# Moving batch 2's state-space stage earlier in all the engine programs and giving it another PSUM bank

A Trainium2 kernel in raw Bass, reviewed for correctness before it was run.

## The reference

~~~python
import numpy as np
import jax
import jax.numpy as jnp
def _softmax(x, axis=-1):
    return jax.nn.softmax(x, axis=axis)
def _gelu(x):
    return jax.nn.gelu(x, approximate=True)
def _silu(x):
    return jax.nn.silu(x)
def _sigmoid(x):
    return jax.nn.sigmoid(x)
def _layernorm(x, axis=-1, eps=1e-05):
    m = jnp.mean(x, axis=axis, keepdims=True)
    v = jnp.var(x, axis=axis, keepdims=True)
    return (x - m) / jnp.sqrt(v + eps)
def _scatter_add(tgt, idx, src, axis=0):
    return tgt.at[idx].add(src)
def _segment_sum(src, seg, n):
    return jax.ops.segment_sum(src, seg, n)
kernel_name = 'mk_decoder_postln_d1_seqx_r8_6a964c'
def setup_inputs(seed: int=0):
    np.random.seed(seed)
    _w = jnp.asarray
    def _rec_inputs():
        import jax
        import jax.numpy as jnp
        _rk = jax.random.key(seed)
        x = -0.000125 + 0.9999 * jax.random.normal(jax.random.fold_in(_rk, 1), (4, 256, 256), jnp.float32)
        _lenS = 256 - jax.random.randint(jax.random.fold_in(_rk, 7), (4,), 0, max(1, 256 // 4) + 1, jnp.int32)
        _lenS2 = 256 - jax.random.randint(jax.random.fold_in(_rk, 8), (4,), 0, max(1, 256 // 4) + 1, jnp.int32)
        fside_BxS2xS2_0 = -3.05549e-07 + 0.0199987 * jax.random.normal(jax.random.fold_in(_rk, 11), (4, 256, 256), jnp.float32)
        _ctx_1024P = jax.random.normal(jax.random.fold_in(_rk, 12), (4, 16, 128), jnp.float32)
        _ctx_1024c = jax.random.dirichlet(jax.random.fold_in(_rk, 512), 0.3 * jnp.ones((16,), jnp.float32), (4, 256))
        _ctx_1024t = jnp.einsum('bsk,bkd->bsd', _ctx_1024c, _ctx_1024P)
        _ctx_1024t = _ctx_1024t * jax.lax.rsqrt(jnp.mean(jnp.square(_ctx_1024t)) + 1e-12) * 0.953939
        ctx_1024 = 6.82029e-06 + 0.0200006 * (_ctx_1024t + 0.3 * jax.random.normal(jax.random.fold_in(_rk, 612), (4, 256, 128), jnp.float32))
        return (x, fside_BxS2xS2_0, ctx_1024)
    x, fside_BxS2xS2_0, ctx_1024 = _rec_inputs()
    def _L0_attn_setup():
        import jax, jax.numpy as jnp
        import numpy as np
        EPS = 0.0001
        NEG_BIAS = 0.01
        key = jax.random.key(seed)
        ks = jax.random.split(key, 9)
        B, L, D_MODEL, HALF = (4, 512, 256, 32)
        return {'u': jax.random.normal(ks[0], (B, L, D_MODEL), dtype=jnp.float32), 'Lambda_unconstrained_re': jax.random.normal(ks[1], (HALF,), dtype=jnp.float32) * 0.1 - 1.0, 'Lambda_im': jax.random.normal(ks[2], (HALF,), dtype=jnp.float32) * 3.0, 'B_re': jax.random.normal(ks[3], (HALF, D_MODEL), dtype=jnp.float32) * 0.02, 'B_im': jax.random.normal(ks[4], (HALF, D_MODEL), dtype=jnp.float32) * 0.02, 'C_re': jax.random.normal(ks[5], (D_MODEL, HALF), dtype=jnp.float32) * 0.05, 'C_im': jax.random.normal(ks[6], (D_MODEL, HALF), dtype=jnp.float32) * 0.05, 'D': jax.random.normal(ks[7], (D_MODEL,), dtype=jnp.float32) * 0.1, 'log_Delta': jax.random.uniform(ks[8], (2 * HALF,), minval=-3.0, maxval=-1.0, dtype=jnp.float32)}
    _L0_attn_all = _L0_attn_setup()
    _L0_attn_in = {k: v for k, v in _L0_attn_all.items() if k in ('Lambda_unconstrained_re', 'Lambda_im', 'B_re', 'B_im', 'C_re', 'C_im', 'D', 'log_Delta')}
    del _L0_attn_all
    def _L0_xattn_setup():
        import jax, jax.numpy as jnp
        import numpy as np
        EPS = 1e-06
        QMAX = 127.0
        def _smooth_quant_linear(x, w):
            amax_x = jnp.max(jnp.abs(x), axis=0)
            amax_w = jnp.max(jnp.abs(w), axis=0)
            s = jnp.sqrt(jnp.maximum(amax_x, EPS) / jnp.maximum(amax_w, EPS))
            s = jnp.maximum(s, EPS)
            xs = x / s
            ws = w * s
            x_scale = jnp.maximum(jnp.max(jnp.abs(xs), axis=-1, keepdims=True), EPS) / QMAX
            w_scale = jnp.maximum(jnp.max(jnp.abs(ws), axis=-1, keepdims=True), EPS) / QMAX
            x_q = jnp.clip(jnp.round(xs / x_scale), -QMAX, QMAX)
            w_q = jnp.clip(jnp.round(ws / w_scale), -QMAX, QMAX)
            return x_q @ w_q.T * x_scale * w_scale.T
        def _expert_forward(xe, guw, dw):
            h = _smooth_quant_linear(xe, guw)
            gate, up = jnp.split(h, 2, axis=-1)
            a = jax.nn.silu(gate) * up
            return _smooth_quant_linear(a, dw)
        key = jax.random.key(seed)
        k1, k2, k3 = jax.random.split(key, 3)
        E, T, D, I = (8, 256, 256, 128)
        x = jax.random.normal(k1, (E, T, D), dtype=jnp.float32)
        gate_up_weight = jax.random.normal(k2, (E, 2 * I, D), dtype=jnp.float32) * 0.02
        down_weight = jax.random.normal(k3, (E, D, I), dtype=jnp.float32) * 0.02
        return {'x': x, 'gate_up_weight': gate_up_weight, 'down_weight': down_weight}
    _L0_xattn_all = _L0_xattn_setup()
    _L0_xattn_in = {k: v for k, v in _L0_xattn_all.items() if k in ()}
    del _L0_xattn_all
    def _L0_ffn_setup():
        import jax, jax.numpy as jnp
        import numpy as np
        from jax import lax
        TOP_K = 2
        NORM_TOPK = True
        W_SCALE = 0.02
        key = jax.random.key(seed)
        k1, k2, k3, k4 = jax.random.split(key, 4)
        B, S, D = (4, 256, 256)
        E, H = (8, 176)
        x = jax.random.normal(k1, (B, S, D), dtype=jnp.float32)
        gate_up_proj = jax.random.normal(k2, (E, 2 * H, D), dtype=jnp.float32) * W_SCALE
        down_proj = jax.random.normal(k3, (E, D, H), dtype=jnp.float32) * W_SCALE
        router_w = jax.random.normal(k4, (E, D), dtype=jnp.float32) * W_SCALE
        return {'x': x, 'gate_up_proj': gate_up_proj, 'down_proj': down_proj, 'router_w': router_w}
    _L0_ffn_all = _L0_ffn_setup()
    _L0_ffn_in = {k: v for k, v in _L0_ffn_all.items() if k in ('gate_up_proj', 'down_proj', 'router_w')}
    del _L0_ffn_all
    return {'x': x, 'fside_BxS2xS2_0': fside_BxS2xS2_0, 'ctx_1024': ctx_1024, 'L0_attn_Lambda_unconstrained_re': _L0_attn_in['Lambda_unconstrained_re'], 'L0_attn_Lambda_im': _L0_attn_in['Lambda_im'], 'L0_attn_B_re': _L0_attn_in['B_re'], 'L0_attn_B_im': _L0_attn_in['B_im'], 'L0_attn_C_re': _L0_attn_in['C_re'], 'L0_attn_C_im': _L0_attn_in['C_im'], 'L0_attn_D': _L0_attn_in['D'], 'L0_attn_log_Delta': _L0_attn_in['log_Delta'], 'L0_ffn_gate_up_proj': _L0_ffn_in['gate_up_proj'], 'L0_ffn_down_proj': _L0_ffn_in['down_proj'], 'L0_ffn_router_w': _L0_ffn_in['router_w']}
def reference(x, fside_BxS2xS2_0, ctx_1024, L0_attn_Lambda_unconstrained_re, L0_attn_Lambda_im, L0_attn_B_re, L0_attn_B_im, L0_attn_C_re, L0_attn_C_im, L0_attn_D, L0_attn_log_Delta, L0_ffn_gate_up_proj, L0_ffn_down_proj, L0_ffn_router_w):
    import jax
    import jax.numpy as jnp
    def _L0_attn_ref(u, Lambda_unconstrained_re, Lambda_im, B_re, B_im, C_re, C_im, D, log_Delta):
        import jax, jax.numpy as jnp
        import numpy as np
        EPS = 0.0001
        NEG_BIAS = 0.01
        half = Lambda_im.shape[0]
        lam_re = -(jax.nn.softplus(Lambda_unconstrained_re) + EPS + NEG_BIAS)
        Lam = lam_re + 1j * Lambda_im
        Delta = jnp.exp(log_Delta[:half])
        Lam_bar = jnp.exp(Lam * Delta)
        B_tilde = (B_re + 1j * B_im).astype(jnp.complex64)
        B_bar = ((Lam_bar - 1.0) / Lam)[:, None] * B_tilde
        Bu = jnp.einsum('bld,nd->bln', u.astype(jnp.complex64), B_bar)
        a = jnp.broadcast_to(Lam_bar, Bu.shape)
        def op(e1, e2):
            a1, b1 = e1
            a2, b2 = e2
            return (a1 * a2, a2 * b1 + b2)
        _, xs = jax.lax.associative_scan(op, (a, Bu), axis=1)
        C_tilde = (C_re + 1j * C_im).astype(jnp.complex64)
        y = 2.0 * jnp.real(jnp.einsum('bln,dn->bld', xs, C_tilde)) + D * u
        return y
    def _L0_xattn_ref(x, gate_up_weight, down_weight):
        import jax, jax.numpy as jnp
        import numpy as np
        EPS = 1e-06
        QMAX = 127.0
        def _smooth_quant_linear(x, w):
            amax_x = jnp.max(jnp.abs(x), axis=0)
            amax_w = jnp.max(jnp.abs(w), axis=0)
            s = jnp.sqrt(jnp.maximum(amax_x, EPS) / jnp.maximum(amax_w, EPS))
            s = jnp.maximum(s, EPS)
            xs = x / s
            ws = w * s
            x_scale = jnp.maximum(jnp.max(jnp.abs(xs), axis=-1, keepdims=True), EPS) / QMAX
            w_scale = jnp.maximum(jnp.max(jnp.abs(ws), axis=-1, keepdims=True), EPS) / QMAX
            x_q = jnp.clip(jnp.round(xs / x_scale), -QMAX, QMAX)
            w_q = jnp.clip(jnp.round(ws / w_scale), -QMAX, QMAX)
            return x_q @ w_q.T * x_scale * w_scale.T
        def _expert_forward(xe, guw, dw):
            h = _smooth_quant_linear(xe, guw)
            gate, up = jnp.split(h, 2, axis=-1)
            a = jax.nn.silu(gate) * up
            return _smooth_quant_linear(a, dw)
        return jax.vmap(_expert_forward)(x, gate_up_weight, down_weight)
    def _L0_ffn_ref(x, gate_up_proj, down_proj, router_w):
        import jax, jax.numpy as jnp
        import numpy as np
        from jax import lax
        TOP_K = 2
        NORM_TOPK = True
        W_SCALE = 0.02
        B, S, D = x.shape
        E = gate_up_proj.shape[0]
        h = x.reshape(-1, D)
        T = h.shape[0]
        logits = h @ router_w.T
        probs = jax.nn.softmax(logits.astype(jnp.float32), axis=-1)
        vals, idx = lax.top_k(probs, TOP_K)
        if NORM_TOPK:
            vals = vals / vals.sum(axis=-1, keepdims=True)
        combine = jnp.zeros((T, E), dtype=probs.dtype)
        combine = combine.at[jnp.arange(T)[:, None], idx].add(vals)
        def step(acc, per_expert):
            gup, dp, cw = per_expert
            gate, up = jnp.split(h @ gup.T, 2, axis=-1)
            y = jax.nn.silu(gate) * up @ dp.T
            return (acc + cw[:, None].astype(acc.dtype) * y, None)
        out, _ = lax.scan(step, jnp.zeros_like(h), (gate_up_proj, down_proj, combine.T))
        return out.reshape(B, S, D)
    x = _layernorm(x + _L0_attn_ref(x, L0_attn_Lambda_unconstrained_re, L0_attn_Lambda_im, L0_attn_B_re, L0_attn_B_im, L0_attn_C_re, L0_attn_C_im, L0_attn_D, L0_attn_log_Delta), axis=-1)
    x = _layernorm(x + _L0_xattn_ref(x, fside_BxS2xS2_0, ctx_1024), axis=-1)
    x = _layernorm(x + _L0_ffn_ref(x, L0_ffn_gate_up_proj, L0_ffn_down_proj, L0_ffn_router_w), axis=-1)
    return x
_drawn_inputs = setup_inputs
def setup_inputs(seed=0):
    import zlib
    import numpy as np
    out = dict(_drawn_inputs(seed))
    spreads = {}
    factors = {'fside_BxS2xS2_0': 5.538,
     'ctx_1024': 5.335,
     'L0_attn_Lambda_unconstrained_re': 7.752,
     'L0_ffn_gate_up_proj': 5.156,
     'L0_ffn_down_proj': 4.776,
     'L0_ffn_router_w': 5.467}
    for name, (base, spread) in spreads.items():
        noise = np.random.default_rng([zlib.crc32(name.encode()), seed]).standard_normal(out[name].shape)
        drawn = base * np.exp(spread * noise) if base else spread * noise
        out[name] = jnp.asarray(drawn.astype(out[name].dtype))
    for name, factor in factors.items():
        out[name] = (out[name] * factor).astype(out[name].dtype)
    return out
~~~

## The kernel before

This version passed the check below.

Parts that the change does not touch are left out, as marked.

~~~python
from contextlib import ExitStack
import math
import concourse.bass as bass
from concourse import mybir
F32 = mybir.dt.float32
F32R = mybir.dt.float32r
BF16 = mybir.dt.bfloat16
U32 = mybir.dt.uint32
ALU = mybir.AluOpType
ACT = mybir.ActivationFunctionType
AX = mybir.AxisListType
P = 128
B = 4
S = 256
D = 256
TT = S // P
DC = D // P
HALF = 32
G4 = 4
I2 = 128
E = 8
H = 176
GU = 2 * H
EH = E * H
HC = EH // P
GUW = E + E * GU
SLOTS = TT * E
BANKS = 3
GROUPS = [(0, 4), (4, 8), (8, HC)]
LAST_GROUPS = [(0, 4), (4, 8), (8, 9), (9, HC)]
NG = len(GROUPS)
LN_EPS = 1e-5
SSM_EPS = 1e-4
NEG_BIAS = 0.01
Q_EPS = 1e-6
QMAX = 127.0
ROUND = 1.5 * 2.0 ** 23
ROUND13 = 1.5 * 2.0 ** 10
EULER = math.e
TWO_PI = 6.2831850
HALF_PI = 1.57079625
assert EH % P == 0 and E + GU <= 512
SLOT_ORDER = [(0, 0), (1, 0)] + [(0, e) for e in range(1, E)] + [(1, e) for e in range(1, E)]
SLOT_OF = {te: k for k, te in enumerate(SLOT_ORDER)}
def groups(b, t):
    return LAST_GROUPS if (b, t) == (B - 1, TT - 1) else GROUPS
def experts_to(chunk):
    return -(-chunk * P // H)
def count_of(b, t, g):
    return (b * TT + t) * NG + g + 1
def halves(b):
    return 2 * (b + 1)
def bank_of(b, k):
    return (b * SLOTS + k) % BANKS
def decoder_block(nc, x, xT, wT, dwT, bT, c1, c2, params, d_rows, guT, dpT, out):
    with ExitStack() as ctx:
        def sb(name, shape, dt=F32):
            return ctx.enter_context(nc.sbuf_tensor(name, shape, dt))
        def sem(name):
            return ctx.enter_context(nc.semaphore(name))
        ps_gu = ctx.enter_context(nc.psum_tensor("ps_gu", [P, BANKS, 512], F32))
        ps_ab = ctx.enter_context(nc.psum_tensor("ps_ab", [P, 2, 512], F32))
        ps_s = ctx.enter_context(nc.psum_tensor("ps_s", [P, 512], F32))
        ps_tr = ctx.enter_context(nc.psum_tensor("ps_tr", [P, 512], F32))
        ps_out = ctx.enter_context(nc.psum_tensor("ps_out", [P, 512], F32))
        ps_a, ps_b = ps_ab[:, 0], ps_ab[:, 1]
        def pair(bank):
            return [bank[:, 0:S], bank[:, S:2 * S]]
        def split(bank):
            return bank[:, 0:2 * S].rearrange("p (c s) -> p c s", c=2)
        apart_ab = [ps_ab[:, i, 0:S] for i in range(2)]
        apart_gu = [ps_gu[:, 1 + i, 0:S] for i in range(2)]
        apart_x2 = [ps_b[:, 0:S], ps_gu[:, 2, 0:S]]
        ps_state = [ps_s[:], ps_gu[:, 0], ps_s[:], ps_s[:]]
        ps_y = [apart_ab] + [pair(ps_state[b]) for b in range(1, B)]
        ps_act = [ps_a[:, 0:S]] + [ps_b[:, 0:S]] * (B - 1)
        ps_dw = [ps_tr[:, 0:D]] + [ps_b[:, S:S + D]] * (B - 1)
        ps_ex = [apart_ab] + [pair(ps_b)] * (B - 1)
        ps_ex_both = [ps_ab[:, :, 0:D]] + [split(ps_b)] * (B - 1)
        ps_x = [apart_gu] + [pair(ps_s)] * (B - 1)
        ps_x_both = [ps_gu[:, 1:3, 0:S]] + [split(ps_s)] * (B - 1)
        ps_q = [apart_ab] + [pair(ps_s)] * (B - 1)
        ps_q_both = [ps_ab[:, :, 0:S]] + [split(ps_s)] * (B - 1)
        ps_w = [apart_gu, pair(ps_out)] + [pair(ps_a)] * (B - 2)
        ps_w_both = [ps_gu[:, 1:3, 0:S], split(ps_out)] + [split(ps_a)] * (B - 2)
        ps_rows2 = [ps_b[:, S:2 * S]] + [ps_a[:, 0:D]] * (B - 1)
        ps_x2 = [apart_x2] + [pair(ps_b)] * (B - 1)
        tokens = sb("tokens", [P, B, TT, D])
        u_feat = sb("u_feat", [P, B, DC, S])
        w_feat = sb("w_feat", [P, B, DC, 2 * I2])
        dw_feat = sb("dw_feat", [P, B, D])
        bt = sb("bt", [P, DC, P])
        c1_raw, c2_raw = sb("c1_raw", [P, D]), sb("c2_raw", [P, D])
        cw1, cw2 = sb("cw1", [P, D]), sb("cw2", [P, D])
        d_raw, diag = sb("d_raw", [P, DC, P]), sb("diag", [P, DC, P])
        par = sb("par", [P, 3])
        gu_raw = sb("gu_raw", [P, DC, GUW])
        gu_hi, gu_lo = sb("gu_hi", [P, DC, GUW], F32R), sb("gu_lo", [P, DC, GUW], F32R)
        dp_raw = sb("dp_raw", [P, HC, D])
        dp_hi, dp_lo = sb("dp_hi", [P, HC, D], F32R), sb("dp_lo", [P, HC, D], F32R)
        ident, ones = sb("ident", [P, P]), sb("ones", [P, P])
        times = sb("times", [P, S])
        expert_no = sb("expert_no", [P, E])
        minus_half, ln_eps = sb("minus_half", [P, TT]), sb("ln_eps", [P, TT])
        half = sb("half", [P, DC])
# ... lines 106 to 160 left out
        dve_chain, act_chain, pool_chain = sem("dve_chain"), sem("act_chain"), sem("pool_chain")
        p_done, z_ready, zc_ready, zs_ready, y_done, y_read, var1_ready, rstd1_ready, bias1_ready, x1_ready, x1T_done = (
            sem(n) for n in ("p_done", "z_ready", "zc_ready", "zs_ready", "y_done", "y_read", "var1_ready",
                             "rstd1_ready", "bias1_ready", "x1_ready", "x1T_done"))
        w_ready, dw_ready, xmax_ready, ratio_ready, inverse_ready, smooth_ready, xs_ready, ws_ready, xsT_done, wsT_done = (
            sem(n) for n in ("w_ready", "dw_ready", "xmax_ready", "ratio_ready", "inverse_ready", "smooth_ready",
                             "xs_ready", "ws_ready", "xsT_done", "wsT_done"))
        qsx_ready, qsw_ready, xqr_ready, wqr_ready, xqT_done, wqT_done, xq_ready, wq_ready = (
            sem(n) for n in ("qsx_ready", "qsw_ready", "xqr_ready", "wqr_ready", "xqT_done", "wqT_done", "xq_ready",
                             "wq_ready"))
        h_done, rows_done, rows_ready, gate_ready, up_ready, sgate_ready, act_ready, ratio2_ready, smooth2_ready = (
            sem(n) for n in ("h_done", "rows_done", "rows_ready", "gate_ready", "up_ready", "sgate_ready",
                             "act_ready", "ratio2_ready", "smooth2_ready"))
        as2_ready, dws2_ready, as2T_done, dws2T_done, qsc2_ready, aqr_ready, dqr_ready, aqT_done, dqT_done = (
# ... lines 175 to 195 left out
                sp.dma_start(dw_feat[:, b], dwT[b]).then_inc(l_dw[b], 16)
            def store(b, t):
                sp.wait_ge(y3_ready[t], b + 1)
                sp.dma_start(out[b, t * P:(t + 1) * P], y3[:, t]).then_inc(stored[t], 16)
            sp.dma_start(par[:], params).then_inc(l_par, 16)
            sp.dma_start(bt[:], bT.rearrange("(c p) m -> p c m", p=P)).then_inc(l_bt, 16)
            load_u(0)
            sp.dma_start(d_raw[:], d_rows.rearrange("p (c m) -> p c m", c=DC)).then_inc(l_d, 16)
            sp.dma_start(c1_raw[:], c1).then_inc(l_c, 16)
            sp.dma_start(c2_raw[:], c2).then_inc(l_c, 16)
            load_u(1)
            load_expert(0)
            load_u(2)
            load_u(3)
            sp.dma_start(gu_raw[:], guT.rearrange("(c p) m -> p c m", p=P)).then_inc(l_gu, 16)
            load_expert(1)
            sp.dma_start(dp_raw[:], dpT.rearrange("(c p) m -> p c m", p=P)).then_inc(l_dp, 16)
            load_expert(2)
            load_expert(3)
            for b in range(B):
                for t in range(TT):
                    store(b, t)
            for t in range(TT):
                sp.wait_ge(stored[t], 16 * B)
        @block.tensor
        def _(pe):
            def gate_up(b, k):
                t, e = SLOT_ORDER[k]
                if k == 0:
                    pe.wait_ge(x2hi_ready, halves(b))
                if b == 0 and k == 0:
                    pe.wait_ge(x1_ready, halves(1))
                if b == 0 and t == 0:
                    pe.wait_ge(gul_ready, DC * (e + 1))
                if b * SLOTS + k >= BANKS:
                    pe.wait_ge(hid_ready, b * SLOTS + k - BANKS + 1)
                lo = 0 if e == 0 else E
                tok, col = slice(t * P, (t + 1) * P), slice(lo + e * GU, E + (e + 1) * GU)
                dst = ps_gu[:, bank_of(b, k), lo:E + GU]
                for c in range(DC):
                    pe.matmul(dst, x2_hi[:, b % 2, c, tok], gu_hi[:, c, col], start=(c == 0), stop=False)
                    pe.matmul(dst, x2_hi[:, b % 2, c, tok], gu_lo[:, c, col], start=False, stop=False)
                if k == 0:
                    pe.wait_ge(x2lo_ready, halves(b))
                for c in range(DC):
                    last = pe.matmul(dst, x2_lo[:, b % 2, c, tok], gu_hi[:, c, col], start=False, stop=(c == DC - 1))
                last.then_inc(gu_done, 1)
            def hid_transpose(b, t, g):
                lo, hi = groups(b, t)[g]
                pe.wait_ge(hid_ready, b * SLOTS + SLOT_OF[t, experts_to(hi) - 1] + 1)
                if count_of(b, t, g) > 1:
                    pe.wait_ge(hid_lo_ready, count_of(b, t, g) - 1)
                for c in range(lo, hi):
                    last = pe.transpose(ps_tr[:, (c - lo) * P:(c - lo + 1) * P], hid[:, t, c * P:(c + 1) * P],
                                        ident[:])
                last.then_inc(hidT_done, 1)
            def down_first(b, t, g):
                lo, hi = groups(b, t)[g]
                pe.wait_ge(hid_hi_ready, count_of(b, t, g))
                if b == 0 and t == 0:
                    pe.wait_ge(dpl_ready, g + 1)
                if g == 0 and b * TT + t > 0:
                    pe.wait_ge(moe_read, b * TT + t)
                elif g == 0:
                    pe.wait_ge(wq_ready, halves(1))
                for c in range(lo, hi):
                    pe.matmul(ps_out[:, 0:D], hid_hi[:, c], dp_hi[:, c], start=(c == 0), stop=False)
                    pe.matmul(ps_out[:, 0:D], hid_hi[:, c], dp_lo[:, c], start=False, stop=False)
            def down_second(b, t, g):
                lo, hi = groups(b, t)[g]
                pe.wait_ge(hid_lo_ready, count_of(b, t, g))
                for c in range(lo, hi):
                    last = pe.matmul(ps_out[:, 0:D], hid_lo[:, c], dp_hi[:, c], start=False, stop=(c == HC - 1))
                if hi == HC:
                    last.then_inc(moe_done, 1)
            def transpose_blocks(dst, a, done):
                for c in range(2):
                    for r in range(2):
                        last = pe.transpose(dst[c][:, r * P:(r + 1) * P], a[:, r, c * P:(c + 1) * P], ident[:])
                last.then_inc(done, 1)
            def transpose_pair(dst, a, done):
                for i in range(2):
                    last = pe.transpose(dst[:, i * P:(i + 1) * P], a[i], ident[:])
                last.then_inc(done, 1)
            def row_broadcast(dst, columns, done):
                transpose_pair(dst, [columns[:, i:i + 1].broadcast_to([P, P]) for i in range(2)], done)
            def state_in(b):
                if b == 0:
                    pe.wait_ge(l_bt, 16)
                pe.wait_ge(l_uf[b], 16)
                if b > 1:
                    pe.wait_ge(rows_ready, b)
                for c in range(DC):
                    last = pe.matmul(ps_state[b][:, 0:S], bt[:, c], u_feat[:, b, c], start=(c == 0),
                                     stop=(c == DC - 1))
                last.then_inc(p_done, 1)
            def residual(b, t):
                for c in range(DC):
                    pe.matmul(ps_y[b][t][:, c * P:(c + 1) * P], u_feat[:, b, c, t * P:(t + 1) * P], diag[:, c],
                              start=(c == 0), stop=False)
            def residual_first(t):
                pe.wait_ge(l_uf[0], 16)
                pe.wait_ge(diag_ready, DC)
                residual(0, t)
            def state_out_c_first(t):
                pe.wait_ge(zc_ready, 1)
                pe.wait_ge(cw_ready, 1)
                pe.matmul(ps_y[0][t], zc[:, 0, t * P:(t + 1) * P], cw1[:], start=False, stop=False)
            def state_out_s_first(t):
                pe.wait_ge(zs_ready, 1)
                pe.wait_ge(cw_ready, 2)
                pe.matmul(ps_y[0][t], zs[:, 0, t * P:(t + 1) * P], cw2[:], start=False,
                          stop=True).then_inc(y_done, 1)
            def state_out(b, t):
                pe.wait_ge(zs_ready, b + 1)
                step = slice(t * P, (t + 1) * P)
                residual(b, t)
                pe.matmul(ps_y[b][t], zc[:, b % 2, step], cw1[:], start=False, stop=False)
                pe.matmul(ps_y[b][t], zs[:, b % 2, step], cw2[:], start=False, stop=True).then_inc(y_done, 1)
            def x1_transpose(b):
                pe.wait_ge(x1_ready, halves(b))
                if b == 1:
                    pe.wait_ge(rows_ready, 1)
                transpose_blocks(ps_x[b], tokens[:, b], x1T_done)
            def xs_transpose(b):
                pe.wait_ge(xs_ready, halves(b))
                transpose_blocks(ps_q[b], xs, xsT_done)
            def ws_transpose(b):
                pe.wait_ge(ws_ready, b + 1)
                if b == 0:
                    pe.wait_ge(xs_ready, halves(0))
                if b > 1:
                    pe.wait_ge(rows2_ready, b)
                transpose_blocks(ps_w[b], ws, wsT_done)
            def xq_transpose(b):
                pe.wait_ge(xqr_ready, halves(b))
                transpose_blocks(ps_q[b], xq_r, xqT_done)
            def wq_transpose(b):
                pe.wait_ge(wqr_ready, halves(b))
                transpose_blocks(ps_w[b], wq_r, wqT_done)
            def scale_broadcast(b):
                pe.wait_ge(qsx_ready, b + 1)
                if b > 0:
                    pe.wait_ge(xq_ready, halves(b))
                row_broadcast(ps_s, qsc, rows_done)
            def expert_in(b):
                pe.wait_ge(xq_ready, halves(b))
                pe.wait_ge(wq_ready, halves(b))
                if b > 0:
                    pe.wait_ge(x2lo_ready, halves(b - 1))
                for h in range(2):
                    for c in range(DC):
                        last = pe.matmul(ps_b[:, h * S:(h + 1) * S], wq[:, c, h * I2:(h + 1) * I2], xq[:, c],
                                         start=(c == 0), stop=(c == DC - 1))
# ... lines 350 to 377 left out
            def x2_transpose(b):
                pe.wait_ge(x2_ready, halves(b))
                transpose_blocks(ps_x2[b], x2[:, b % 2], x2T_done)
            def keep_busy(n):
                for _ in range(n):
                    pe.matmul(ps_gu[:, 2, 0:P], ones[:], ones[:], start=True, stop=True)
            pe.wait_ge(ones_ready, 1)
            keep_busy(10)
            state_in(0)
            state_in(1)
            residual_first(0)
            residual_first(1)
            state_out_c_first(0)
            state_out_c_first(1)
            state_out_s_first(0)
            state_out_s_first(1)
            keep_busy(8)
            x1_transpose(0)
            xs_transpose(0)
            ws_transpose(0)
            scale_broadcast(0)
            xq_transpose(0)
            wq_transpose(0)
            state_out(1, 0)
            state_out(1, 1)
            expert_in(0)
            x1_transpose(1)
            as2_transpose(0)
            dws2_transpose(0)
            aq_transpose(0)
            dq_transpose(0)
            scale2_broadcast(0)
            expert_out(0)
            xs_transpose(1)
            ws_transpose(1)
            x2_transpose(0)
            gate_up(0, 0)
            xq_transpose(1)
            wq_transpose(1)
            gate_up(0, 1)
            scale_broadcast(1)
            gate_up(0, 2)
            gate_up(0, 3)
            expert_in(1)
            state_in(2)
            gate_up(0, 4)
            gate_up(0, 5)
            state_out(2, 0)
            state_out(2, 1)
            hid_transpose(0, 0, 0)
            gate_up(0, 6)
            as2_transpose(1)
            dws2_transpose(1)
            gate_up(0, 7)
            x1_transpose(2)
            gate_up(0, 8)
            aq_transpose(1)
            dq_transpose(1)
            hid_transpose(0, 0, 1)
            gate_up(0, 9)
            scale2_broadcast(1)
            expert_out(1)
            down_first(0, 0, 0)
            down_second(0, 0, 0)
            gate_up(0, 10)
            hid_transpose(0, 0, 2)
            xs_transpose(2)
            ws_transpose(2)
            gate_up(0, 11)
            down_first(0, 0, 1)
            down_second(0, 0, 1)
            gate_up(0, 12)
            gate_up(0, 13)
            xq_transpose(2)
            wq_transpose(2)
            down_first(0, 0, 2)
            down_second(0, 0, 2)
            hid_transpose(0, 1, 0)
            gate_up(0, 14)
            scale_broadcast(2)
# ... lines 458 to 471 left out
            gate_up(1, 3)
            state_in(3)
            gate_up(1, 4)
            gate_up(1, 5)
            state_out(3, 0)
            state_out(3, 1)
            hid_transpose(1, 0, 0)
            gate_up(1, 6)
# ... lines 480 to 598 left out
        def _(act):
# ... lines 600 to 638 left out
            def silu(b, k):
                act.wait_ge(gu_done, b * SLOTS + k + 1)
                if k < TT:
                    act.wait_ge(gap_ready, b + 1)
                act.activation(sil[:, bank_of(b, k)], ps_gu[:, bank_of(b, k), E:E + H],
                               ACT.Silu).then_inc(sil_ready, 1)
            def hid_hi_copy(b, t, g):
                lo, hi = groups(b, t)[g]
                act.wait_ge(hidT_done, count_of(b, t, g))
                act.activation(hid_hi[:, lo:hi], ps_tr[:, 0:(hi - lo) * P].rearrange("p (c m) -> p c m", m=P),
                               ACT.Copy).then_inc(hid_hi_ready, 1)
            def x1_norm(b, t):
                act.wait_ge(bias1_ready, (b + 1) * TT - t)
                act.activation(tokens[:, b, t], ps_y[b][t], ACT.Identity, scale=rs1[:, b, 1, t:t + 1],
                               bias=rs1[:, b, 3, t:t + 1]).then_inc(x1_ready, 1)
            def smooth_x(b, c):
                act.wait_ge(inverse_ready, b + 1)
# ... lines 656 to 679 left out
            def rows_copy(b):
                act.wait_ge(rows_done, b + 1)
                act.activation(scale_rows[:], ps_s[:, 0:S], ACT.Copy).then_inc(rows_ready, 1)
            def expert_silu(b):
                act.wait_ge(gate_ready, b + 1)
# ... lines 685 to 732 left out
            act.preload_act_table_set("silu_and_others")
            step_angles()
            phase_size()
            phase_table()
            cosines()
            sines()
            x1_norm(0, 1)
            gate_up_hi(0)
            smooth_x(0, 0)
            smooth_w(0)
            gate_up_hi(1)
            quant_x(0, 0)
            quant_w(0, 0)
            unround_first(xq[:, 0], apart_ab[0], xqT_done, xq_ready)
            rows_copy(0)
            unround_first(wq[:, 0], apart_gu[0], wqT_done, wq_ready)
            x1_norm(1, 0)
            x1_norm(1, 1)
            expert_silu(0)
            gate_up_hi(2)
            gate_up_hi(3)
            smooth2_w(0)
            gate_up_hi(4)
            quant_a(0)
            unround_a(0)
            rows2_copy(0)
            smooth_x(1, 0)
            smooth_x(1, 1)
            smooth_w(1)
            gate_up_hi(5)
            x2_norm(0, 1)
            quant_x(1, 0)
            quant_x(1, 1)
            x2_hi_first(0)
            x2_hi_first(1)
            quant_w(1, 0)
            quant_w(1, 1)
            unround_x(1)
            unround_w(1)
            gate_up_hi(6)
            gate_up_hi(7)
            gap_tanh(0)
            silu(0, 0)
            silu(0, 1)
            rows_copy(1)
            silu(0, 2)
            down_hi(0)
            down_hi(1)
            down_hi(2)
            silu(0, 3)
            expert_silu(1)
            silu(0, 4)
            silu(0, 5)
            smooth2_w(1)
            silu(0, 6)
            hid_hi_copy(0, 0, 0)
            x1_norm(2, 0)
            x1_norm(2, 1)
            silu(0, 7)
            quant_a(1)
            quant_d(1)
            silu(0, 8)
            unround_both(1)
            rows2_copy(1)
            silu(0, 9)
            smooth_x(2, 0)
            smooth_x(2, 1)
            smooth_w(2)
            hid_hi_copy(0, 0, 1)
            silu(0, 10)
            silu(0, 11)
            quant_x(2, 0)
            quant_x(2, 1)
            quant_w(2, 0)
            quant_w(2, 1)
            hid_hi_copy(0, 0, 2)
            silu(0, 12)
            x2_norm(1, 0)
            x2_norm(1, 1)
            silu(0, 13)
            unround_x(2)
            unround_w(2)
            silu(0, 14)
            hid_hi_copy(0, 1, 0)
            rows_copy(2)
            silu(0, 15)
            x2_hi_copy(1)
            hid_hi_copy(0, 1, 1)
            moe_norm(0, 0)
# ... lines 822 to 832 left out
            hid_hi_copy(1, 0, 0)
            x1_norm(3, 0)
            x1_norm(3, 1)
            silu(1, 7)
            moe_norm(0, 1)
# ... lines 838 to 929 left out
        def _(pool):
# ... lines 931 to 976 left out
            def rstd_biased(rs, mv, rstd_ready, bias_ready, n):
# ... lines 978 to 980 left out
                for t in reversed(range(TT)):
                    pool.tensor_scalar(rs[:, 3, t:t + 1], mv[:, t, 0:1], rs[:, 1, t:t + 1], -1.0, ALU.mult,
                                       ALU.mult).then_inc(bias_ready, 1)
            def rstd1(b):
                pool.wait_ge(var1_ready, b + 1)
                rstd_biased(rs1[:, b], mv1[:, b], rstd1_ready, bias1_ready, b + 1)
# ... lines 987 to 1006 left out
                pool.wait_ge(var3_ready, b * TT + t + 1)
                column3 = [rs3[:, t, i:i + 1] for i in range(4)]
                then(pool.tensor_tensor(column3[0], mv3[:, t, 1:2], ln_eps[:, 0:1], ALU.add))
                then(pool.tensor_tensor(column3[1], column3[0], minus_half[:, 0:1], ALU.pow))
                pool.tensor_scalar(column3[3], mv3[:, t, 0:1], column3[1], -1.0, ALU.mult, ALU.mult).then_inc(rstd3_ready, 1)
            def rstd3_last():
                pool.wait_ge(var3_ready, B * TT)
                then(pool.tensor_tensor(rs3[:, 1, 0:1], mv3[:, 1, 1:2], ln_eps[:, 0:1], ALU.add))
                pool.tensor_tensor(rs3[:, 1, 1:2], rs3[:, 1, 0:1], minus_half[:, 0:1], ALU.pow).then_inc(rstd3_ready, 1)
            constants()
            step_size()
            identity()
            decay_of_step()
            small_constants()
            factors()
            output_weights(0)
            output_weights(1)
            rstd1(0)
            gate_up_lo(0, 0)
            smoothing(0)
            gate_up_lo(0, 1)
            gate_up_lo(1, 0)
            gate_up_lo(1, 1)
            rstd1(1)
            gate_up_lo(2, 0)
            gate_up_lo(2, 1)
            smoothing2(0)
            gate_up_lo(3, 0)
            gate_up_lo(3, 1)
            smoothing(1)
            gate_up_lo(4, 0)
            rstd2(0)
            gate_up_lo(4, 1)
            gate_up_lo(5, 0)
            gate_up_lo(5, 1)
            gate_up_lo(6, 0)
            gate_up_lo(6, 1)
            gate_up_lo(7, 0)
            gate_up_lo(7, 1)
            down_lo(0)
            down_lo(1)
            down_lo(2)
            smoothing2(1)
            rstd1(2)
            smoothing(2)
            rstd2(1)
            rstd3(0, 0)
            smoothing2(2)
            rstd1(3)
            rstd3(0, 1)
            smoothing(3)
            rstd2(2)
            rstd3(1, 0)
            smoothing2(3)
            rstd3(1, 1)
            rstd2(3)
            rstd3(2, 0)
            rstd3(2, 1)
            rstd3(3, 0)
            rstd3_last()
        @block.vector
        def _(dve):
            steps = [0]
            def then(ins):
                steps[0] += 1
                ins.then_inc(dve_chain, 1)
                dve.wait_ge(dve_chain, steps[0])
            def column(i):
                return sv[:, i:i + 1]
            def constants():
                half_turn = HALF * 2
                dve.memset(half_pi[:], HALF_PI)
                dve.memset(round_bias[:], ROUND)
                dve.memset(unround_bias[:], -ROUND)
                dve.memset(signs[0:half_turn, 0:1], -1.0)
# ... lines 1082 to 1138 left out
            def weight_max2(b):
# ... lines 1140 to 1143 left out
                dve.reciprocal(rec_w[:, b, col], amax_w[:, b, col]).then_inc(dw_ready, 1)
            def state_scan(b):
                dve.wait_ge(p_done, b + 1)
                if b == 0:
                    dve.wait_ge(table_ready, 1)
                    dve.wait_ge(decay_ready, 1)
                v, z = ps_state[b][:, S:2 * S], ps_state[b][:, 0:S]
                then(dve.tensor_tensor(v, z, table[:], ALU.mult))
                dve.tensor_tensor_scan(z, sv[:, 7:8].broadcast_to([P, S]), v, 0.0, ALU.mult,
                                       ALU.add).then_inc(z_ready, 1)
            def state_turn_c(b):
                dve.wait_ge(z_ready, b + 1)
                if b >= 2:
                    dve.wait_ge(y_done, (b - 1) * TT)
                if b == 0:
                    dve.wait_ge(trig_ready, 1)
                dve.tensor_tensor(zc[:, b % 2], ps_state[b][:, 0:S], cos_t[:], ALU.mult).then_inc(zc_ready, 1)
            def state_turn_s(b):
                dve.wait_ge(z_ready, b + 1)
                if b >= 2:
                    dve.wait_ge(y_done, (b - 1) * TT)
                if b == 0:
                    dve.wait_ge(trig_ready, 2)
                dve.tensor_tensor(zs[:, b % 2], ps_state[b][:, 0:S], sin_t[:], ALU.mult).then_inc(zs_ready, 1)
            def state_statistics(b, t):
                dve.wait_ge(y_done, t + 1 if b == 0 else (b + 1) * TT)
                dve.bn_stats(st1[:, b, t], ps_y[b][t]).then_inc(y_read, 1)
            def state_aggregate(b):
                dve.wait_ge(y_read, (b + 1) * TT)
                for t in range(TT):
                    last = dve.bn_aggr(mv1[:, b, t], st1[:, b, t])
                last.then_inc(var1_ready, 1)
            def x1_norm_first():
                dve.wait_ge(rstd1_ready, 1)
                dve.tensor_scalar(tokens[:, 0, 0], ps_y[0][0], mv1[:, 0, 0, 0:1], rs1[:, 0, 1, 0:1], ALU.subtract,
                                  ALU.mult).then_inc(x1_ready, 1)
            def x_max(b):
                dve.wait_ge(x1T_done, b + 1)
# ... lines 1182 to 1220 left out
            def gate_scale(b):
                dve.wait_ge(h_done, b + 1)
                dve.wait_ge(rows_ready, b + 1)
                dve.scalar_tensor_tensor(gate[:], ps_b[:, 0:S], qsc[:, 2:3], scale_rows[:], ALU.mult,
                                         ALU.mult).then_inc(gate_ready, 1)
            def up_scale(b):
                dve.wait_ge(h_done, b + 1)
                dve.wait_ge(rows_ready, b + 1)
                dve.scalar_tensor_tensor(ps_b[:, S:2 * S], ps_b[:, S:2 * S], qsc[:, 3:4], scale_rows[:], ALU.mult,
                                         ALU.mult).then_inc(up_ready, 1)
# ... lines 1231 to 1288 left out
            def x2_lo_sub(b):
                dve.wait_ge(x2hi_ready, halves(b))
                dve.tensor_tensor(x2_lo[:, b % 2], split(ps_b), x2_hi[:, b % 2], ALU.subtract).then_inc(x2lo_ready, DC)
            def route_gap(b):
                for t in range(TT):
                    dve.wait_ge(gu_done, b * SLOTS + t + 1)
                    last = dve.tensor_copy(logits[:, t], ps_gu[:, bank_of(b, t), 0:E])
                then(last)
                for t in range(TT):
# ... lines 1298 to 1320 left out
            def hidden(b, k):
# ... lines 1322 to 1328 left out
                dve.scalar_tensor_tensor(hid[:, t, e * H:(e + 1) * H], sil[:, n], combine[:, t, e:e + 1],
                                         ps_gu[:, n, E + H:E + GU], ALU.mult, ALU.mult).then_inc(hid_ready, 1)
            def hid_lo_sub(b, t, g):
                lo, hi = groups(b, t)[g]
# ... lines 1333 to 1352 left out
            residual_weights(1)
            state_scan(0)
            state_turn_c(0)
            state_turn_s(0)
            output_weights(0)
            output_weights(1)
            weight_max2(0)
            state_statistics(0, 0)
            state_statistics(0, 1)
            state_aggregate(0)
            weight_max(0)
            x1_norm_first()
            state_scan(1)
            x_max(0)
            smooth_ratio(0)
            state_turn_c(1)
            state_turn_s(1)
            smooth_inverse(0)
            smooth_x_first()
            quant_scales_x(0)
            quant_x_first()
            quant_scales_w(0)
            quant_w_first()
            unround_first(xq[:, 1], apart_ab[1], xqT_done, xq_ready)
            unround_first(wq[:, 1], apart_gu[1], wqT_done, wq_ready)
            state_statistics(1, 0)
            state_statistics(1, 1)
            state_aggregate(1)
            gate_scale(0)
            up_scale(0)
            weight_max(1)
            expert_act(0)
            act_ratio(0)
            x_max(1)
            smooth2_a(0)
            smooth_ratio(1)
            smooth_inverse(1)
            quant_scales2(0)
            quant_d_first()
            weight_max2(1)
            unround_first(dq, ps_dw[0], dqT_done, dq_ready)
            expert_sum(0)
            expert_statistics(0)
            quant_scales_x(1)
            x2_norm_first()
            quant_scales_w(1)
            x2_lo_first(0)
            x2_lo_first(1)
            route_gap(0)
            route_hot(0)
            route_shares(0)
            hidden(0, 0)
            hidden(0, 1)
            hidden(0, 2)
            hidden(0, 3)
            gate_scale(1)
            up_scale(1)
            hidden(0, 4)
            expert_act(1)
            act_ratio(1)
            state_scan(2)
            state_turn_c(2)
            state_turn_s(2)
            hidden(0, 5)
            smooth2_a(1)
            weight_max(2)
            weight_max2(2)
            hidden(0, 6)
            state_statistics(2, 0)
            state_statistics(2, 1)
            state_aggregate(2)
            hidden(0, 7)
            quant_scales2(1)
            hid_lo_sub(0, 0, 0)
            hidden(0, 8)
            x_max(2)
            smooth_ratio(2)
            smooth_inverse(2)
            hidden(0, 9)
            hid_lo_sub(0, 0, 1)
            hidden(0, 10)
            expert_sum(1)
            expert_statistics(1)
            quant_scales_x(2)
            quant_scales_w(2)
            hidden(0, 11)
            hid_lo_sub(0, 0, 2)
            hidden(0, 12)
            hidden(0, 13)
            hidden(0, 14)
            moe_add(0, 0)
            moe_statistics(0, 0)
            hid_lo_sub(0, 1, 0)
            hidden(0, 15)
            x2_lo_sub(1)
            hid_lo_sub(0, 1, 1)
            route_gap(1)
            route_hot(1)
            route_shares(1)
            hidden(1, 0)
            hidden(1, 1)
            hid_lo_sub(0, 1, 2)
# ... lines 1455 to 1460 left out
            act_ratio(2)
            state_scan(3)
            state_turn_c(3)
            state_turn_s(3)
            hidden(1, 5)
            smooth2_a(2)
# ... lines 1467 to 1470 left out
            hidden(1, 6)
            state_statistics(3, 0)
            state_statistics(3, 1)
            state_aggregate(3)
            hidden(1, 7)
            quant_scales2(2)
# ... lines 1477 to 1571 left out
def kernel(x, fside_BxS2xS2_0, ctx_1024, L0_attn_Lambda_unconstrained_re, L0_attn_Lambda_im, L0_attn_B_re,
# ... lines 1573 to 1583 left out
    arrays = {
# ... lines 1585 to 1591 left out
        "params": np.tile(rows, (G4, 1)),
        "d_rows": np.tile(np.asarray(L0_attn_D)[None, :], (P, 1)),
# ... lines 1594 to 1598 left out
    for name, a in arrays.items():
        a = np.ascontiguousarray(a)
        ins[f"in_{name}"] = a
        args[name] = nc.dram_tensor(f"in_{name}", a.shape, mybir.dt.from_np(a.dtype), kind="ExternalInput").ap()
    args["out"] = nc.dram_tensor("out", (B, S, D), F32, kind="ExternalOutput").ap()
# ... lines 1604 to 1607 left out
~~~

## The change

The change starts the recurrence of batch 2 before batch 0's gate/up matmuls, so that its scan, rotation, output projection and first layer norm fill time in the expert phase of batch 0. To free `ps_s`, `ps_state[2]` moves to `ps_gu[:, 0]`, which batch 1 has released once its x1 rows are normalised and which the gate/up slots do not yet use. The waits follow the bank: `state_in(2)` waits for batch 1's x1, the first `gate_up` waits for batch 2's x1, and `x1_transpose(2)` now waits for the scale rows that last used `ps_s`. The calls on TensorE, ScalarE, GpSimd and VectorE are moved to match.

~~~diff
--- before.py
+++ after.py
@@ -70,9 +70,9 @@
             return bank[:, 0:2 * S].rearrange("p (c s) -> p c s", c=2)
         apart_ab = [ps_ab[:, i, 0:S] for i in range(2)]
         apart_gu = [ps_gu[:, 1 + i, 0:S] for i in range(2)]
         apart_x2 = [ps_b[:, 0:S], ps_gu[:, 2, 0:S]]
-        ps_state = [ps_s[:], ps_gu[:, 0], ps_s[:], ps_s[:]]
+        ps_state = [ps_s[:], ps_gu[:, 0], ps_gu[:, 0], ps_s[:]]
         ps_y = [apart_ab] + [pair(ps_state[b]) for b in range(1, B)]
         ps_act = [ps_a[:, 0:S]] + [ps_b[:, 0:S]] * (B - 1)
         ps_dw = [ps_tr[:, 0:D]] + [ps_b[:, S:S + D]] * (B - 1)
         ps_ex = [apart_ab] + [pair(ps_b)] * (B - 1)
@@ -223,9 +223,9 @@
                 t, e = SLOT_ORDER[k]
                 if k == 0:
                     pe.wait_ge(x2hi_ready, halves(b))
                 if b == 0 and k == 0:
-                    pe.wait_ge(x1_ready, halves(1))
+                    pe.wait_ge(x1_ready, halves(2))
                 if b == 0 and t == 0:
                     pe.wait_ge(gul_ready, DC * (e + 1))
                 if b * SLOTS + k >= BANKS:
                     pe.wait_ge(hid_ready, b * SLOTS + k - BANKS + 1)
@@ -282,9 +282,11 @@
             def state_in(b):
                 if b == 0:
                     pe.wait_ge(l_bt, 16)
                 pe.wait_ge(l_uf[b], 16)
-                if b > 1:
+                if b == 2:
+                    pe.wait_ge(x1_ready, halves(1))
+                if b == 3:
                     pe.wait_ge(rows_ready, b)
                 for c in range(DC):
                     last = pe.matmul(ps_state[b][:, 0:S], bt[:, c], u_feat[:, b, c], start=(c == 0),
                                      stop=(c == DC - 1))
@@ -313,10 +315,10 @@
                 pe.matmul(ps_y[b][t], zc[:, b % 2, step], cw1[:], start=False, stop=False)
                 pe.matmul(ps_y[b][t], zs[:, b % 2, step], cw2[:], start=False, stop=True).then_inc(y_done, 1)
             def x1_transpose(b):
                 pe.wait_ge(x1_ready, halves(b))
-                if b == 1:
-                    pe.wait_ge(rows_ready, 1)
+                if b in (1, 2):
+                    pe.wait_ge(rows_ready, b)
                 transpose_blocks(ps_x[b], tokens[:, b], x1T_done)
             def xs_transpose(b):
                 pe.wait_ge(xs_ready, halves(b))
                 transpose_blocks(ps_q[b], xs, xsT_done)
@@ -409,8 +411,11 @@
             scale2_broadcast(0)
             expert_out(0)
             xs_transpose(1)
             ws_transpose(1)
+            state_in(2)
+            state_out(2, 0)
+            state_out(2, 1)
             x2_transpose(0)
             gate_up(0, 0)
             xq_transpose(1)
             wq_transpose(1)
@@ -418,13 +423,10 @@
             scale_broadcast(1)
             gate_up(0, 2)
             gate_up(0, 3)
             expert_in(1)
-            state_in(2)
             gate_up(0, 4)
             gate_up(0, 5)
-            state_out(2, 0)
-            state_out(2, 1)
             hid_transpose(0, 0, 0)
             gate_up(0, 6)
             as2_transpose(1)
             dws2_transpose(1)
@@ -760,8 +762,10 @@
             smooth_x(1, 1)
             smooth_w(1)
             gate_up_hi(5)
             x2_norm(0, 1)
+            x1_norm(2, 0)
+            x1_norm(2, 1)
             quant_x(1, 0)
             quant_x(1, 1)
             x2_hi_first(0)
             x2_hi_first(1)
@@ -785,10 +789,8 @@
             silu(0, 5)
             smooth2_w(1)
             silu(0, 6)
             hid_hi_copy(0, 0, 0)
-            x1_norm(2, 0)
-            x1_norm(2, 1)
             silu(0, 7)
             quant_a(1)
             quant_d(1)
             silu(0, 8)
@@ -1034,8 +1036,9 @@
             gate_up_lo(3, 0)
             gate_up_lo(3, 1)
             smoothing(1)
             gate_up_lo(4, 0)
+            rstd1(2)
             rstd2(0)
             gate_up_lo(4, 1)
             gate_up_lo(5, 0)
             gate_up_lo(5, 1)
@@ -1046,9 +1049,8 @@
             down_lo(0)
             down_lo(1)
             down_lo(2)
             smoothing2(1)
-            rstd1(2)
             smoothing(2)
             rstd2(1)
             rstd3(0, 0)
             smoothing2(2)
@@ -1386,12 +1388,18 @@
             x_max(1)
             smooth2_a(0)
             smooth_ratio(1)
             smooth_inverse(1)
+            state_scan(2)
+            state_turn_c(2)
+            state_turn_s(2)
             quant_scales2(0)
             quant_d_first()
             weight_max2(1)
             unround_first(dq, ps_dw[0], dqT_done, dq_ready)
+            state_statistics(2, 0)
+            state_statistics(2, 1)
+            state_aggregate(2)
             expert_sum(0)
             expert_statistics(0)
             quant_scales_x(1)
             x2_norm_first()
@@ -1409,19 +1417,13 @@
             up_scale(1)
             hidden(0, 4)
             expert_act(1)
             act_ratio(1)
-            state_scan(2)
-            state_turn_c(2)
-            state_turn_s(2)
             hidden(0, 5)
             smooth2_a(1)
             weight_max(2)
             weight_max2(2)
             hidden(0, 6)
-            state_statistics(2, 0)
-            state_statistics(2, 1)
-            state_aggregate(2)
             hidden(0, 7)
             quant_scales2(1)
             hid_lo_sub(0, 0, 0)
             hidden(0, 8)
~~~

## The check

The check is the build for the chip, then a run in the instruction-level simulator with its race detector on. The run must end, and the outputs must be finite and agree with the reference within bounds. The ways it can end:

A. it passes
B. a data race: two accesses to the same memory (SBUF, PSUM or DRAM) that nothing orders, a PSUM bank conflict among them
C. a semaphore race: a wait that different increments can meet, or an increment or clear that is not ordered with a wait and can change what the wait sees
D. deadlock or hang: instructions wait on each other for ever, whether the build finds the cycle, the simulator stops, or the run times out
E. NaN or inf turns up in an output or on the way
F. wrong values: finite, but they differ from the reference by more than the check allows
G. a read of memory that was never written or still holds another tile's data, or an access out of bounds
H. the build refuses the kernel: no space, an operand or instruction that the hardware rules do not allow, or a check of the builder such as low-precision accumulation
I. the chip stops the program with an error

## The review, before the run

Every engine here runs its block in program order, so a moved call carries its wait in front of everything listed after it. The four new orders therefore have to be compared with one another.

**PSUM bank `ps_gu[:, 0]`.**
- Batch 1's last reader is `x1_norm(1, *)`. `state_in(2)` waits on `x1_ready >= halves(1)`, which is 4. The increments are `x1_norm_first`, `x1_norm(0, 1)` and two from `x1_norm(1, *)`, so 4 means batch 1 has been read.
- DVE's reads of batch 1 in `state_statistics(1, *)` precede those norms through `y_read`, `var1_ready` and `bias1_ready`.
- On leaving, `gate_up(0, 0)` writes bank 0 and waits on `x1_ready >= halves(2)`, which is 6, so batch 2's norms have read it. Safe.

**PSUM bank `ps_s`.** `x1_transpose(2)` waits on `rows_ready >= 2`, after `rows_copy(1)` has read the bank. `state_in(3)` keeps `rows_ready >= 3`. Safe.

**`zc`/`zs` slot 0.** `state_turn_c(2)` and `state_turn_s(2)` wait on `y_done >= 2`, so batch 0's projections have read the slot. Safe.

**`x1_norm(2, *)` and `rstd1(2)`.** The norms need `bias1_ready` at 6 and 5, and `rstd1(2)` needs `var1_ready >= 3`. Calls keep batch order, so the counts still identify the right batch. `rs1` and `mv1` are indexed by batch. Safe as counts.

**Shapes and numerics.** `pair(ps_state[2])` gives two 256-column halves of one bank, as for batch 1. The first residual matmul clears the bank's bits for that half, and the two halves run one after the other. Arithmetic is unchanged.

**Cross-engine order: the least trusted place.** The new VectorE order is:

`smooth_inverse(1)`, `state_scan(2)`, `state_turn_c(2)`, `state_turn_s(2)`, `quant_scales2(0)`, `quant_d_first()`, `weight_max2(1)`, `unround_first(dq, ps_dw[0], dqT_done, dq_ready)`.

`state_scan(2)` opens with `dve.wait_ge(p_done, b + 1)`, that is `p_done >= 3`. The visible source of `p_done` is one increment per `state_in`. After `state_in(0)` and `state_in(1)` it stands at 2, so the third must come from `state_in(2)`.

On TensorE the order is:

`as2_transpose(0)`, `dws2_transpose(0)`, `aq_transpose(0)`, `dq_transpose(0)`, `scale2_broadcast(0)`, `expert_out(0)`, `xs_transpose(1)`, `ws_transpose(1)`, `state_in(2)`.

So `state_in(2)` is behind `dq_transpose(0)`. That transpose needs batch 0's quantised down weights. ScalarE has `quant_a(0)` but no `quant_d(0)`; for batch 0 the producer is VectorE's `quant_d_first()`. Its call now stands after `state_scan(2)`.

The body of `dq_transpose` is not shown, but `xq_transpose` and `wq_transpose` show the pattern of waiting on a quantised-ready count (`xqr_ready`, `wqr_ready`), and `dqr_ready` exists. Without such a wait the earlier version would have raced.

The cycle is therefore:
1. VectorE at `state_scan(2)` waits for `p_done` 3.
2. TensorE cannot reach `state_in(2)` until `dq_transpose(0)` passes.
3. `dq_transpose(0)` waits for `quant_d_first()`, which is behind item 1 on VectorE.

Two more edges close the same loop. `aq_transpose(0)` needs ScalarE's `quant_a(0)`, which needs the scales from `quant_scales2(0)`, also behind the scan. `expert_out(0)` needs `dq`, which the later `unround_first(dq, ...)` writes. No single reordered wait avoids all three.

In the old order `state_scan(2)` followed `act_ratio(1)`, long after these calls, and `state_in(2)` followed `expert_in(1)`, so the loop did not exist.

**What happens before the stall.** TensorE stops by `aq_transpose(0)`, before any write to the new bank. ScalarE waits at `quant_a(0)`, before the moved `x1_norm(2, *)`. GpSimd waits in `rstd1(2)` for `var1_ready` 3. No newly ordered memory access executes, so a race or a wrong value cannot appear first.

Chances: A 3%, B 1%, C 0.5%, D 94%, E 0.2%, F 0.5%, G 0.3%, H 0.3%, I 0.2%.

Forecast: D

## The result

The version deadlocked.

~~~text
DeadlockException: Deadlock detected!
simulate(): machine quiescent with 37 timeline(s) still parked — deadlock:
  core 0 I-1402: parked on SemWait { wait: SyncWait { sync_type: semaphore, id: 188, ant_name: Some("qsc2_ready"), wait_mode: sem_ge_imm, wait_value: Some(1), wait_reg: None }, receive_overhead_ns: 8 }
  core 0 I-1403: parked on DeviceAcquire { device: Engine { engine: Activation, component: WAIT_STAGE }, role: OTHER, parts: DeviceParts { mask: 65535, mode: 0 } }
  core 0 I-1405: parked on DeviceAcquire { device: Engine { engine: Activation, component: WAIT_STAGE }, role: OTHER, parts: DeviceParts { mask: 65535, mode: 0 } }
  core 0 I-1407: parked on DeviceAcquire { device: Engine { engine: Activation, component: WAIT_STAGE }, role: OTHER, parts: DeviceParts { mask: 65535, mode: 0 } }
  core 0 I-1409: parked on DeviceAcquire { device: Engine { engine: Activation, component: WAIT_STAGE }, role: OTHER, parts: DeviceParts { mask: 65535, mode: 0 } }
  core 0 I-1411: parked on DeviceAcquire { device: Engine { engine: Activation, component: WAIT_STAGE }, role: OTHER, parts: DeviceParts { mask: 65535, mode: 0 } }
  core 0 I-1413: parked on DeviceAcquire { device: Engine { engine: Activation, component: WAIT_STAGE }, role: OTHER, parts: DeviceParts { mask: 65535, mode: 0 } }
  core 0 I-1853: parked on SemWait { wait: SyncWait { sync_type: semaphore, id: 152, ant_name: Some("var1_ready"), wait_mode: sem_ge_imm, wait_value: Some(3), wait_reg: None }, receive_overhead_ns: 35 }
  core 0 I-1855: parked on DeviceAcquire { device: Engine { engine: Pool, component: WAIT_STAGE }, role: OTHER, parts: DeviceParts { mask: 65535, mode: 0 } }
  core 0 I-1857: parked on DeviceAcquire { device: Engine { engine: Pool, component: WAIT_STAGE }, role: OTHER, parts: DeviceParts { mask: 65535, mode: 0 } }
  core 0 I-1858: parked on DeviceAcquire { device: Engine { engine: Pool, component: WAIT_STAGE }, role: OTHER, parts: DeviceParts { mask: 65535, mode: 0 } }
  core 0 I-1860: parked on DeviceAcquire { device: Engine { engine: Pool, component: WAIT_STAGE }, role: OTHER, parts: DeviceParts { mask: 65535, mode: 0 } }
  core 0 I-1862: parked on DeviceAcquire { device: Engine { engine: Pool, component: WAIT_STAGE }, role: OTHER, parts: DeviceParts { mask: 65535, mode: 0 } }
  core 0 I-1864: parked on DeviceAcquire { device: Engine { engine: Pool, component: WAIT_STAGE }, role: OTHER, parts: DeviceParts { mask: 65535, mode: 0 } }
  core 0 I-1865: parked on DeviceAcquire { device: Engine { engine: Pool, component: WAIT_STAGE }, role: OTHER, parts: DeviceParts { mask: 65535, mode: 0 } }
[cut]
~~~

## The repair

A later version passed the same check. Against the failing version:

~~~diff
--- before.py
+++ after.py
@@ -398,27 +398,27 @@
             xs_transpose(0)
             ws_transpose(0)
             scale_broadcast(0)
             xq_transpose(0)
             wq_transpose(0)
             state_out(1, 0)
             state_out(1, 1)
             expert_in(0)
             x1_transpose(1)
+            state_in(2)
             as2_transpose(0)
             dws2_transpose(0)
             aq_transpose(0)
             dq_transpose(0)
             scale2_broadcast(0)
             expert_out(0)
             xs_transpose(1)
             ws_transpose(1)
-            state_in(2)
             state_out(2, 0)
             state_out(2, 1)
             x2_transpose(0)
             gate_up(0, 0)
             xq_transpose(1)
             wq_transpose(1)
             gate_up(0, 1)
             scale_broadcast(1)
             gate_up(0, 2)
~~~

## Which parts matter

Each of these was run through the same check:

- only the part of the repair at lines 407 to 407 (from `as2_transpose(0)`) of the failing version: passed the check
- only the part of the repair at lines 415 to 415 (from `state_in(2)`) of the failing version: deadlocked, as before

## Why

The fault is a wait cycle through three engines. It comes from where two calls for batch 2 were placed relative to the expert phase of batch 0.

On VectorE the change puts `state_scan(2)` after `smooth_inverse(1)` and before `quant_scales2(0)`. The scan opens with `dve.wait_ge(p_done, b + 1)`, here 3. The visible source of `p_done` is one increment per `state_in`, so `state_in(0)` and `state_in(1)` bring it to 2.

The third increment belongs to TensorE's `state_in(2)`. The failing version calls it after `ws_transpose(1)`, behind `as2_transpose(0)`, `dws2_transpose(0)`, `aq_transpose(0)`, `dq_transpose(0)`, `scale2_broadcast(0)` and `expert_out(0)`.

In code order the cycle is:

1. VectorE stands at `state_scan(2)`, waiting for `p_done` 3. `quant_scales2(0)` is the later call.
2. ScalarE stands at `quant_a(0)`, after `gate_up_hi(4)`, waiting for the scales of `quant_scales2(0)`.
3. TensorE stands by `aq_transpose(0)`, which needs the output of `quant_a(0)`. `state_in(2)` is the later call.

The printed log fits this. I-1402 is parked on `qsc2_ready` at value 1, and the entries after it queue behind the wait stage of `Activation`. I-1853 is parked on `var1_ready` at value 3. That is GpSimd in `rstd1(2)`, waiting for `state_aggregate(2)`, which follows the scan on VectorE. GpSimd is downstream of the cycle, not part of it. No VectorE or TensorE entry stands in the printed part of the log, and the bodies of `quant_a`, `aq_transpose` and `quant_scales2` are left out. Those links rest on call names, the named semaphore and the runs of parts.

The repair moves `state_in(2)` to just after `x1_transpose(1)`. Its wait `pe.wait_ge(x1_ready, halves(1))` asks for 4, which `x1_transpose(1)` has already waited for. Apart from the load wait on `l_uf[2]` it adds no dependency, so TensorE can supply `p_done` 3 before it needs anything behind the scan.

The runs of parts decide which lines matter. Adding the early call at line 407 alone passed. Deleting the late call at line 415 alone deadlocked as before. Without any `state_in(2)`, only `state_in(3)` could supply the third increment, and it is much later on TensorE. The early call is therefore the cure, and it removes the cycle rather than quieting the check.

Deleting the late call has nothing to do with the deadlock, but it should stay in the repair. With both calls `p_done` reaches 4 before `state_in(3)`, so `state_scan(3)`'s wait for 4 no longer proves that `state_in(3)` has run. That variant still passed. A possible reason is that other waits order the two, but the left-out lines do not let this be settled. The repeated matmul also rewrites columns 0 to `S` of the bank, which `state_out(2, 0)` then starts afresh.

The new bank for `ps_state[2]`, the changed waits, and the moved ScalarE, GpSimd and VectorE calls all remain in the passing version. None of them needed to change.

## On a chip

It would hang on a chip too: the cycle lies in the kernel's own semaphore waits, and no engine can pass its wait to reach the releasing call. The Trainium skill's "Debugging Trainium Hangs" page names an unsatisfiable set of semaphore waits as a cause of hangs and gives `NRT_TIMEOUT` as a report of one. No chip run is shown.

## The review in hindsight

The review forecast D and was right. The deciding step was setting the new VectorE order beside the TensorE order and counting `p_done`: two increments available, three required, and the third behind batch 0's expert-phase transposes.

Three smaller points are off. "No single reordered wait avoids all three" is refuted by the run of parts: one early `state_in(2)` call, placed before `as2_transpose(0)`, avoids all three edges. The first residual matmul clears the written-bits of the whole 2 KiB bank in the quadrants it writes, as the Trainium skill's PSUM page states, not only those "for that half"; nothing in the outcome rests on this. The last point is emphasis. The numbered cycle runs through `dq_transpose(0)` and `quant_d_first()`, and the `aq_transpose(0)` edge is added afterwards. On TensorE `aq_transpose(0)` comes before `dq_transpose(0)`, so it blocks first. The log fits that, with ScalarE parked on `qsc2_ready`. The review's own paragraph "What happens before the stall" agrees with the printed log on ScalarE and on GpSimd at `var1_ready` 3; TensorE's place is not printed.

## What to carry to other kernels

When a stage is moved earlier on several in-order engines, write the new call orders side by side. For each moved wait, find the call that raises its semaphore and check that nothing in front of that call needs work listed after the wait.
Freeing the bank is a separate question: here the bank waits were kept in the passing version, and the repair changed only the place of the producer on TensorE.
When moving a producer, delete the old call as well. A duplicate can pass the check while leaving a counting semaphore one too high for later waits.
